# A change to a kernel

A Trainium2 kernel in raw Bass. Each change is traced through the code before it is run; then its result is given, and at the end why.

## The inputs

From the reference program:

~~~python
kernel_name = 'mk_macaron_d1_jaxref_r8_6b26a0'
_drawn_inputs = setup_inputs
def setup_inputs(seed: int=0):
    np.random.seed(seed)
    _w = jnp.asarray
    def _L0_attn_setup():
        import jax, jax.numpy as jnp
        import numpy as np
        HEADS = 8
        BLOCK = 32
        key = jax.random.key(seed)
        ks = jax.random.split(key, 4)
        b, n, d, f = (4, 512, 128, 128)
        x = jax.random.normal(ks[0], (b, n, d), dtype=jnp.float32)
        w_qkv = jax.random.normal(ks[1], (3 * d, d), dtype=jnp.float32) * d ** (-0.5)
        w_out = jax.random.normal(ks[2], (d, d), dtype=jnp.float32) * d ** (-0.5)
        b_out = jnp.zeros((d,), dtype=jnp.float32)
        proj = jax.random.normal(ks[3], (HEADS, d // HEADS, f), dtype=jnp.float32) * (d // HEADS) ** (-0.5)
        return {'x': x, 'w_qkv': w_qkv, 'w_out': w_out, 'b_out': b_out, 'proj': proj}
    _L0_attn_in = _L0_attn_setup()
    def _L0_ffn_setup():
        import jax, jax.numpy as jnp
        import numpy as np
        HIDDEN = 128
        INTER = 512
        key = jax.random.key(seed)
        k1, k2, k3, k4, k5 = jax.random.split(key, 5)
        hidden_states = jax.random.normal(k1, (4, 256, HIDDEN), dtype=jnp.float32)
        W1 = jax.random.normal(k2, (HIDDEN, INTER), dtype=jnp.float32) * (1.0 / np.sqrt(HIDDEN))
        b1 = jax.random.normal(k3, (INTER,), dtype=jnp.float32) * 0.02
        W2 = jax.random.normal(k4, (INTER, HIDDEN), dtype=jnp.float32) * (1.0 / np.sqrt(INTER))
        b2 = jax.random.normal(k5, (HIDDEN,), dtype=jnp.float32) * 0.02
        return {'hidden_states': hidden_states, 'W1': W1, 'b1': b1, 'W2': W2, 'b2': b2}
    _L0_ffn_in = _L0_ffn_setup()
    _d = {'L0_attn_x': _L0_attn_in['x'], 'L0_attn_w_qkv': _L0_attn_in['w_qkv'], 'L0_attn_w_out': _L0_attn_in['w_out'], 'L0_attn_b_out': _L0_attn_in['b_out'], 'L0_attn_proj': _L0_attn_in['proj'], 'L0_ffn_W1': _L0_ffn_in['W1'], 'L0_ffn_b1': _L0_ffn_in['b1'], 'L0_ffn_W2': _L0_ffn_in['W2'], 'L0_ffn_b2': _L0_ffn_in['b2']}
    _x0 = _d['L0_attn_x']
    _d['L0_attn_x'] = jax.random.normal(jax.random.fold_in(jax.random.key(seed), 1), (4, 512, 128), dtype=_x0.dtype)
    del _x0
    return _d
def setup_inputs(seed=0):
    import zlib
    import numpy as np
    out = dict(_drawn_inputs(seed))
    spreads = {'L0_attn_b_out': (0.0, 0.1)}
    factors = {'L0_attn_proj': 4.806, 'L0_ffn_b1': 5.173, 'L0_ffn_b2': 3.11}
    for name, (base, spread) in spreads.items():
        noise = np.random.default_rng([zlib.crc32(name.encode()), seed]).standard_normal(out[name].shape)
        drawn = base * np.exp(spread * noise) if base else spread * noise
        out[name] = jnp.asarray(drawn.astype(out[name].dtype))
    for name, factor in factors.items():
        out[name] = (out[name] * factor).astype(out[name].dtype)
    return out
~~~

## The kernel

This version passes the check below.

~~~python
from contextlib import ExitStack
import concourse.bass as bass
from concourse import mybir
F32 = mybir.dt.float32
F32R = mybir.dt.float32r
ALU = mybir.AluOpType
ACT = mybir.ActivationFunctionType
P = 128
D = 128
INTER = 512
NI = INTER // P
HEADS = 8
HD = D // HEADS
F = 128
BLOCK = 32
CHUNK = 512
NT = CHUNK // P
NB = P // BLOCK
VW = HD + 1
ROWS = 4 * HD
HALF = HEADS // 2
GROUP = 2
NG = HEADS // GROUP
FEAT_BUFS = 3
EPS = 1e-5
Z_EPS = 1e-8
def macaron_kernel(nc, x, w_qkv, w_out, b_out, proj, W1, b1, W2, b2, out):
    B, N, _ = x.shape
    NC = B * N // CHUNK
    x_chunks = x.rearrange("b n d -> (b n) d").rearrange("(c t p) d -> c p t d", p=P, t=NT)
    x_others = x.rearrange("b n d -> (b n) d")[CHUNK:, :].rearrange("(t p) d -> p t d", p=P)
    out_chunks = out.rearrange("b n d -> (b n) d").rearrange("(c t p) d -> c p t d", p=P, t=NT)
    with ExitStack() as ctx:
        def sb(name, shape, dt=F32):
            return ctx.enter_context(nc.sbuf_tensor(name, shape, dt))
        def sem(name):
            return ctx.enter_context(nc.semaphore(name))
        w1 = sb("w1", [P, INTER])
        w1_hi = sb("w1_hi", [P, INTER], F32R)
        w1_lo = sb("w1_lo", [P, INTER], F32R)
        w2 = sb("w2", [P, NI, D])
        wqkv_rows = sb("wqkv_rows", [P, 3, D])
        wqk_hi = sb("wqk_hi", [P, 2, D], F32R)
        wqk_lo = sb("wqk_lo", [P, 2, D], F32R)
        wv_hi = sb("wv_hi", [P, D], F32R)
        wv_lo = sb("wv_lo", [P, D], F32R)
        wout_rows = sb("wout_rows", [P, D])
        woutT = sb("woutT", [P, D])
        proj_rows = sb("proj_rows", [ROWS, HEADS, F])
        proj_round = sb("proj_round", [ROWS, HEADS, F], F32R)
        proj_packed = sb("proj_packed", [ROWS + 1, HEADS, F], F32R)
        b1_rows = sb("b1_rows", [NI, P])
        b1_cols = sb("b1_cols", [P, NI])
        b2_bc = sb("b2_bc", [P, D])
        b2_half = sb("b2_half", [P, D])
        bout_bc = sb("bout_bc", [P, D])
        ident = sb("ident", [P, P])
        minus_half = sb("minus_half", [P, NC * NT])
        minus_one = sb("minus_one", [P, 1])
        ones = sb("ones", [P, HEADS * 2 * CHUNK // P])
        x_in = sb("x_in", [P, NC, NT, D])
        x_b2 = sb("x_b2", [P, NC, NT, D])
        x1 = sb("x1", [P, NT, D])
        x1_bout = sb("x1_bout", [P, NT, D])
        x2 = sb("x2", [P, NT, D])
        x2_b2 = sb("x2_b2", [P, NT, D])
        x3 = sb("x3", [P, NT, D])
        tiles = [NC * NT, NT, NT]
        stats = [sb(f"stats{k}", [P, tiles[k], 6]) for k in range(3)]
        gap = [sb(f"gap{k}", [P, tiles[k]]) for k in range(3)]
        gap_sq = [sb(f"gap_sq{k}", [P, tiles[k]]) for k in range(3)]
        both = [sb(f"both{k}", [P, tiles[k], 2]) for k in range(3)]
        spread = [sb(f"spread{k}", [P, tiles[k]]) for k in range(3)]
        mean = [sb(f"mean{k}", [P, tiles[k]]) for k in range(3)]
        var_eps = [sb(f"var_eps{k}", [P, tiles[k]]) for k in range(3)]
        rstd = [sb(f"rstd{k}", [P, tiles[k]]) for k in range(3)]
        xn = [sb(f"xn{k}", [P, tiles[k], D]) for k in range(3)]
        xnT_hi = [sb(f"xnT_hi{k}", [P, tiles[k] * P], F32R) for k in range(3)]
        xnT_lo = [sb(f"xnT_lo{k}", [P, tiles[k] * P], F32R) for k in range(3)]
        hidden = [sb(f"hidden{k}", [P, NI, CHUNK]) for k in range(2)]
        qk_hi = sb("qk_hi", [P, 2, CHUNK], F32R)
        qk_lo = sb("qk_lo", [P, 2, CHUNK], F32R)
        qk_packed = sb("qk_packed", [ROWS + 1, HEADS, 2, CHUNK], F32R)
        expo = sb("expo", [P, 2, 2, CHUNK])
        feat = sb("feat", [P, FEAT_BUFS, 2, CHUNK])
        scores_sb = sb("scores_sb", [P, 2, GROUP, NT, BLOCK])
        v_blocks = sb("v_blocks", [P, NT, HEADS, NB, VW])
        z = sb("z", [P, 2, HALF, NB])
        z_inv = sb("z_inv", [P, 2, HALF, NB])
        attn = sb("attn", [P, NB, HEADS, HD])
        attnT = sb("attnT", [P, NT, NB, BLOCK])
        wide = [ctx.enter_context(nc.psum_tensor(f"wide{i}", [P, 2, CHUNK], F32)) for i in range(2)]
        S = ctx.enter_context(nc.psum_tensor("S", [P, CHUNK], F32))[:, :]
        O = ctx.enter_context(nc.psum_tensor("O", [P, CHUNK], F32))[:, :]
        X = [ctx.enter_context(nc.psum_tensor(f"X{i}", [P, CHUNK], F32))[:, :] for i in range(2)]
        w_loaded = [sem(f"w_loaded{i}") for i in range(9)]
        x_first = sem("x_first")
        x_rest = sem("x_rest")
        qk_moved = [sem(f"qk_moved{g}") for g in range(2)]
        stored = sem("stored")
        pool_set = sem("pool_set")
        w1_hi_ready = sem("w1_hi_ready")
        w_act = sem("w_act")
        consts = sem("consts")
        w_turned = sem("w_turned")
        w_split = sem("w_split")
        turned = [sem(f"turned{k}") for k in range(3)]
        hidden_sum = [sem(f"hidden_sum{k}") for k in range(2)]
        y_sum = [sem(f"y_sum{k}") for k in range(2)]
        qk_sum = sem("qk_sum")
        v_sum = sem("v_sum")
        t_sum = sem("t_sum")
        scored = sem("scored")
        mixed = sem("mixed")
        attn_turned = sem("attn_turned")
        out_sum = sem("out_sum")
        exp_done = sem("exp_done")
        scores_out = sem("scores_out")
        xn_hi = [sem(f"xn_hi{k}") for k in range(3)]
        hidden_ready = [sem(f"hidden_ready{k}") for k in range(2)]
        q_hi_ready = sem("q_hi_ready")
        v_ready = sem("v_ready")
        attnT_ready = sem("attnT_ready")
        stat_part = [sem(f"stat_part{k}") for k in range(3)]
        xn_ready = [sem(f"xn_ready{k}") for k in range(3)]
        xn_lo = [sem(f"xn_lo{k}") for k in range(3)]
        feat_ready = sem("feat_ready")
        z_part = sem("z_part")
        attn_ready = sem("attn_ready")
        x1_ready = sem("x1_ready")
        x2_ready = sem("x2_ready")
        x3_ready = sem("x3_ready")
        k_hi_ready = sem("k_hi_ready")
        qk_lo_ready = sem("qk_lo_ready")
        rstd_ready = [sem(f"rstd_ready{k}") for k in range(3)]
        x_b2_ready = sem("x_b2_ready")
        x1_bout_ready = sem("x1_bout_ready")
        x2_b2_ready = sem("x2_b2_ready")
        W_W1, W_QKV, W_B1, W_W2, W_PROJ, W_OUT, W_BOUT, W_B2, W_ONES = range(9)
        def wait(eng, semaphore, count):
            if not isinstance(count, int) or count > 0:
                eng.wait_ge(semaphore, count)
        TILES = [slice(0, NT // 2), slice(NT // 2, NT)]
        TOKENS = [slice(0, CHUNK // 2), slice(CHUNK // 2, CHUNK)]
        LAST_BANKS = [X[1], S]
        LAST_SUM_BANKS = [wide[0][:, 0, :], wide[0][:, 1, :], wide[1][:, 0, :], wide[1][:, 1, :]]
        FIRST_NORM_BANKS = [None, X[0], O, S]
        FIRST_SUM_BANKS = [O, S, wide[0][:, 0, :], wide[0][:, 1, :]]
        block = ctx.enter_context(nc.Block())
        def schedule(eng, step):
            step(0, ahead=True, ffn_b=False)
            with eng.Fori(1, NC - 1) as c:
                step(c, ahead=True, ffn_b=True)
            step(NC - 1, ahead=False, ffn_b=True)
        @block.sync
        def _(sp):
            def move_qk(c):
                def spread_rows(source, g, first):
                    heads = slice(g * HALF, (g + 1) * HALF)
                    for r in (first, first + 2 * HD):
                        sp.dma_start(qk_packed[r:r + HD, heads, :, :].bitcast(F32),
                                     source[g * HALF * HD:(g + 1) * HALF * HD, :, :].bitcast(F32)
                                     ).then_inc(qk_moved[g], 16)
                wait(sp, q_hi_ready, c + 1)
                wait(sp, k_hi_ready, c + 1)
                spread_rows(qk_hi, 0, 0)
                wait(sp, qk_lo_ready, 2 * c + 2)
                spread_rows(qk_lo, 0, HD)
                spread_rows(qk_hi, 1, 0)
                spread_rows(qk_lo, 1, HD)
            def store(c):
                wait(sp, x3_ready, c + 1)
                sp.dma_start(out_chunks[c], x3[:, :, :]).then_inc(stored, 16)
            def step(c, ahead, ffn_b):
                if ahead:
                    move_qk(c + 1)
                if ffn_b:
                    store(c - 1)
            sp.dma_start(x_in[:, 0, :, :], x_chunks[0]).then_inc(x_first, 16)
            sp.dma_start(w1[:, :], W1).then_inc(w_loaded[W_W1], 16)
            sp.dma_start(wqkv_rows[:, :, :], w_qkv.rearrange("(s r) d -> r s d", s=3)).then_inc(w_loaded[W_QKV], 16)
            sp.dma_start(b2_bc[:, :], b2.rearrange("(a d) -> a d", a=1).broadcast_to([P, D])).then_inc(w_loaded[W_B2], 16)
            sp.dma_start(wout_rows[:, :], w_out).then_inc(w_loaded[W_OUT], 16)
            sp.dma_start(w2[:, :, :], W2.rearrange("(i p) d -> p i d", p=P)).then_inc(w_loaded[W_W2], 16)
            for r in range(0, ROWS, HD):
                sp.dma_start(proj_rows[r:r + HD, :, :], proj.rearrange("h d f -> d h f")).then_inc(w_loaded[W_PROJ], 16)
            sp.dma_start(x_in[:, 1:, :, :].rearrange("p c t d -> p (c t) d"), x_others).then_inc(x_rest, 16)
            sp.wait_ge(consts, 2)
            sp.dma_start(qk_packed[ROWS:ROWS + 1, :, :, :].bitcast(F32), ones[:, :]).then_inc(w_loaded[W_ONES], 16)
            sp.dma_start(proj_packed[ROWS:ROWS + 1, :, :].bitcast(F32), ones[0:HEADS * F // (HEADS * 2 * CHUNK // P), :]
                         ).then_inc(w_loaded[W_ONES], 16)
            sp.dma_start(bout_bc[:, :], b_out.rearrange("(a d) -> a d", a=1).broadcast_to([P, D])).then_inc(w_loaded[W_BOUT], 16)
            move_qk(0)
            schedule(sp, step)
            for g in range(2):
                sp.wait_ge(x3_ready, NC + g)
                sp.dma_start(out_chunks[NC - 1][:, TILES[g], :], x3[:, TILES[g], :]).then_inc(stored, 16)
            sp.wait_ge(stored, 16 * (NC + 1))
        @block.tensor
        def _(pe):
            def turn_normed(k, c, bank, tiles=slice(0, NT)):
                first = NT * c if k == 0 else 0
                for t in range(tiles.start, tiles.stop):
                    wait(pe, xn_ready[k], NT * c + t + 1)
                    mm = pe.transpose(bank[:, t * P:(t + 1) * P], xn[k][:, first + t, :], ident[:, :])
                mm.then_inc(turned[k], 1)
            def split_product(bank, w_hi, w_lo, k, tokens=slice(0, CHUNK)):
                pe.matmul(bank, w_hi, xnT_hi[k][:, tokens], start=True, stop=False)
                pe.matmul(bank, w_lo, xnT_hi[k][:, tokens], start=False, stop=False)
                return pe.matmul(bank, w_hi, xnT_lo[k][:, tokens], start=False, stop=True)
            def ffn_up(k, c, i, bank, tokens=None):
                cols = slice(i * P, (i + 1) * P)
                if tokens is None:
                    tokens = bass.ds(c * CHUNK, CHUNK) if k == 0 else slice(0, CHUNK)
                split_product(bank, w1_hi[:, cols], w1_lo[:, cols], 2 * k, tokens).then_inc(hidden_sum[k], 1)
            def ffn_down(k, call, i, bank, tiles=slice(0, NT)):
                wait(pe, hidden_ready[k], NI * call + i + 1)
                for t in range(tiles.start, tiles.stop):
                    mm = pe.matmul(bank[:, t * D:(t + 1) * D], hidden[k][:, i, t * P:(t + 1) * P], w2[:, i, :],
                                   start=(i == 0 and t == tiles.start),
                                   stop=(i == NI - 1 and t == tiles.stop - 1))
                if i == NI - 1:
                    mm.then_inc(y_sum[k], 1)
            def qk_product(tokens=slice(0, CHUNK)):
                for s in range(2):
                    mm = split_product(wide[0][:, s, tokens], wqk_hi[:, s, :], wqk_lo[:, s, :], 1, tokens)
                    if tokens.stop == CHUNK:
                        mm.then_inc(qk_sum, 1)
            def v_product():
                for t in range(NT):
                    bank, tokens = wide[1][:, 0, t * D:(t + 1) * D], slice(t * P, (t + 1) * P)
                    pe.matmul(bank, xnT_hi[1][:, tokens], wv_hi[:, :], start=True, stop=False)
                    pe.matmul(bank, xnT_hi[1][:, tokens], wv_lo[:, :], start=False, stop=False)
                    mm = pe.matmul(bank, xnT_lo[1][:, tokens], wv_hi[:, :], start=False, stop=True)
                mm.then_inc(v_sum, 1)
            def feature_product(c, h):
                for s in range(2):
                    mm = pe.matmul(wide[h % 2][:, s, :], proj_packed[:, h, :], qk_packed[:, h, s, :],
                                   start=True, stop=True)
                mm.then_inc(t_sum, 1)
            def first_features(c):
                wait(pe, qk_moved[0], 4 * 16 * (c + 1))
                feature_product(c, 0)
                wait(pe, v_ready, NB * (c + 1))
                feature_product(c, 1)
            def score(c, h):
                wait(pe, feat_ready, HEADS * c + h + 1)
                if h and h % GROUP == 0:
                    wait(pe, scores_out, NG * c + h // GROUP)
                for t in range(NT):
                    for j in range(NB):
                        tok = slice(t * P + j * BLOCK, t * P + (j + 1) * BLOCK)
                        col = ((h % GROUP) * NT + t) * BLOCK
                        mm = pe.matmul(S[j * BLOCK:(j + 1) * BLOCK, col:col + BLOCK],
                                       feat[:, h % FEAT_BUFS, 1, tok], feat[:, h % FEAT_BUFS, 0, tok],
                                       start=True, stop=True)
                mm.then_inc(scored, 1)
            def mix(c, g):
                wait(pe, scores_out, NG * c + g + 1)
                for hh in range(GROUP):
                    h = g * GROUP + hh
                    col = (h % HALF) * NB * VW
                    for t in range(NT):
                        mm = pe.matmul(O[t * BLOCK:(t + 1) * BLOCK, col:col + NB * VW],
                                       scores_sb[:, g % 2, hh, t, :],
                                       v_blocks[:, t, h, :, :].rearrange("p j w -> p (j w)"),
                                       start=True, stop=True)
                mm.then_inc(mixed, 1)
            def turn_attn(c, bank):
                wait(pe, attn_ready, 2 * c + 2)
                for j in range(NB):
                    mm = pe.transpose(bank[:, j * P:(j + 1) * P],
                                      attn[:, j, :, :].rearrange("p h d -> p (h d)"), ident[:, :])
                mm.then_inc(attn_turned, 1)
            def out_product(c, bank):
                wait(pe, attnT_ready, c + 1)
                for t in range(NT):
                    mm = pe.matmul(bank[:, t * D:(t + 1) * D],
                                   attnT[:, t, :, :].rearrange("p j q -> p (j q)"), woutT[:, :],
                                   start=True, stop=True)
                mm.then_inc(out_sum, 1)
            def step(c, ahead, ffn_b):
                if ahead:
                    wait(pe, xn_lo[0], c + 3)
                    ffn_up(0, c + 1, 0, X[0])
                    ffn_up(0, c + 1, 1, X[1])
                if ffn_b:
                    turn_normed(2, c - 1, O)
                if ahead:
                    wait(pe, hidden_ready[0], NI * (c + 2) + 1)
                    ffn_up(0, c + 1, 2, X[0])
                wait(pe, feat_ready, HEADS * c + 1)
                feature_product(c, 2)
                if ahead:
                    wait(pe, hidden_ready[0], NI * (c + 2) + 2)
                    ffn_up(0, c + 1, 3, X[1])
                else:
                    wait(pe, xn_lo[2], c)
                    ffn_up(1, c - 1, 0, X[0])
                    ffn_up(1, c - 1, 1, X[1])
                wait(pe, feat_ready, HEADS * c + 2)
                feature_product(c, 3)
                score(c, 0)
                score(c, 1)
                if ahead:
                    wait(pe, hidden_ready[0], NI * (c + 2) + 3)
                    ffn_down(0, c + 2, 0, X[0])
                    ffn_down(0, c + 2, 1, X[0])
                else:
                    wait(pe, hidden_ready[1], NI * (c - 1) + 1)
                    ffn_up(1, c - 1, 2, X[0])
                wait(pe, feat_ready, HEADS * c + 3)
                wait(pe, qk_moved[1], 4 * 16 * (c + 1))
                feature_product(c, 4)
                score(c, 2)
                if ahead:
                    ffn_down(0, c + 2, 2, X[0])
                    ffn_down(0, c + 2, 3, X[0])
                else:
                    wait(pe, hidden_ready[1], NI * (c - 1) + 2)
                    ffn_up(1, c - 1, 3, X[1])
                wait(pe, feat_ready, HEADS * c + 4)
                feature_product(c, 5)
                score(c, 3)
                if ffn_b:
                    wait(pe, xn_lo[2], c)
                mix(c, 0)
                if not ahead:
                    wait(pe, hidden_ready[1], NI * (c - 1) + 3)
                    ffn_down(1, c - 1, 0, X[0])
                wait(pe, feat_ready, HEADS * c + 5)
                feature_product(c, 6)
                score(c, 4)
                mix(c, 1)
                if ahead and ffn_b:
                    ffn_up(1, c - 1, 0, X[1])
                if not ahead:
                    ffn_down(1, c - 1, 1, X[0])
                wait(pe, feat_ready, HEADS * c + 6)
                feature_product(c, 7)
                score(c, 5)
                if ahead:
                    wait(pe, x1_ready, c + 3)
                    if ffn_b:
                        ffn_up(1, c - 1, 1, X[0])
                score(c, 6)
                if ahead:
                    if ffn_b:
                        wait(pe, hidden_ready[1], NI * (c - 1) + 1)
                    turn_normed(1, c + 1, X[1])
                    if ffn_b:
                        wait(pe, hidden_ready[1], NI * (c - 1) + 2)
                        ffn_up(1, c - 1, 2, X[0])
                score(c, 7)
                if ahead:
                    wait(pe, feat_ready, HEADS * c + 7)
                    wait(pe, xn_hi[1], c + 3)
                    wait(pe, xn_lo[1], c + 3)
                    qk_product()
                wait(pe, attn_ready, 2 * c + 1)
                mix(c, 2)
                mix(c, 3)
                if ahead and ffn_b:
                    ffn_up(1, c - 1, 3, X[1])
                    ffn_down(1, c - 1, 0, S)
                    wait(pe, hidden_ready[1], NI * (c - 1) + 3)
                turn_attn(c, X[0] if ahead else X[1])
                if ahead:
                    wait(pe, feat_ready, HEADS * c + 8)
                    v_product()
                out_product(c, O)
                if ahead:
                    first_features(c + 1)
                    if ffn_b:
                        for i in range(1, NI):
                            ffn_down(1, c - 1, i, S)
                else:
                    ffn_down(1, c - 1, 2, X[0])
                    ffn_down(1, c - 1, 3, X[0])
            pe.wait_ge(consts, 1)
            pe.wait_ge(w_loaded[W_B1], 16)
            pe.transpose(S[:, 0:NI], b1_rows[:, :], ident[0:NI, 0:NI]).then_inc(w_turned, 1)
            for g in range(2):
                turn_normed(0, 0, X[g], TILES[g])
            pe.wait_ge(w_loaded[W_QKV], 16)
            for s in range(3):
                pe.transpose(wide[1][:, 0, s * D:(s + 1) * D], wqkv_rows[:, s, :], ident[:, :])
            pe.wait_ge(w_loaded[W_OUT], 16)
            pe.transpose(wide[1][:, 0, 3 * D:4 * D], wout_rows[:, :], ident[:, :]).then_inc(w_turned, 1)
            pe.wait_ge(w_split, 1)
            pe.wait_ge(w_loaded[W_W2], 16)
            for g in range(2):
                wait(pe, xn_lo[0], g + 1)
                for i in range(NI):
                    if g == 1:
                        wait(pe, hidden_ready[0], i + 1)
                    ffn_up(0, 0, i, FIRST_SUM_BANKS[i][:, TOKENS[g]], TOKENS[g])
            for g in range(2):
                for i in range(NI):
                    ffn_down(0, g, i, X[g], TILES[g])
            for g in range(2):
                turn_normed(1, 0, FIRST_SUM_BANKS[g], TILES[g])
            pe.wait_ge(w_split, 8)
            for g in range(2):
                wait(pe, xn_hi[1], g + 1)
                wait(pe, xn_lo[1], g + 1)
                qk_product(TOKENS[g])
            v_product()
            for c in range(1, NC):
                turn_normed(0, c, FIRST_NORM_BANKS[c])
            pe.wait_ge(w_split, 9)
            pe.wait_ge(w_act, 4)
            pe.wait_ge(w_loaded[W_ONES], 32)
            pe.wait_ge(consts, 7)
            first_features(0)
            schedule(pe, step)
            for g in range(2):
                turn_normed(2, NC - 1, LAST_BANKS[g], TILES[g])
            for g in range(2):
                wait(pe, xn_lo[2], NC + g)
                for i in range(NI):
                    if g == 1:
                        wait(pe, hidden_ready[1], NI * (NC - 1) + i + 1)
                    ffn_up(1, NC - 1, i, LAST_SUM_BANKS[i][:, TOKENS[g]], TOKENS[g])
            for g in range(2):
                for i in range(NI):
                    ffn_down(1, NC - 1 + g, i, LAST_BANKS[g], TILES[g])
        @block.scalar
        def _(act):
            def normed_hi(k, call, bank, tokens=slice(0, CHUNK)):
                wait(act, turned[k], call + 1)
                nc.scalar.copy(xnT_hi[k][:, tokens], bank).then_inc(xn_hi[k], 1)
            def relu(k, call, i, bank, tokens=slice(0, CHUNK)):
                wait(act, hidden_sum[k], NI * call + i + 1)
                nc.scalar.activation(hidden[k][:, i, tokens], bank, ACT.Relu,
                                     bias=b1_cols[:, i:i + 1]).then_inc(hidden_ready[k], 1)
            def exp(c, h):
                wait(act, t_sum, HEADS * c + h + 1)
                wait(act, feat_ready, HEADS * c + h - 1)
                nc.scalar.activation(expo[:, h % 2, :, :], wide[h % 2][:, :, :], ACT.Exp,
                                     bias=minus_one[:, 0:1]).then_inc(exp_done, 1)
            def scores_copy(c, g):
                wait(act, scored, HEADS * c + GROUP * (g + 1))
                wait(act, mixed, NG * c + g - 1)
                nc.scalar.copy(scores_sb[:, g % 2, :, :, :].rearrange("p h t q -> p (h t q)"),
                               S[:, 0:GROUP * NT * BLOCK]).then_inc(scores_out, 1)
            def q_hi_copy(c):
                wait(act, qk_sum, 2 * c + 1)
                for g in range(2):
                    wait(act, qk_moved[g], 4 * 16 * c)
                nc.scalar.copy(qk_hi[:, 0, :], wide[0][:, 0, :]).then_inc(q_hi_ready, 1)
            def v_copy(c):
                wait(act, v_sum, c + 1)
                wait(act, mixed, NG * c)
                for j in range(NB):
                    rows = slice(j * BLOCK, (j + 1) * BLOCK)
                    nc.scalar.copy(v_blocks[rows, :, :, j, 0:HD].rearrange("p t h d -> p (t h) d"),
                                   wide[1][rows, 0, :].rearrange("p (th d) -> p th d", d=HD)).then_inc(v_ready, 1)
            def attn_copy(c, bank):
                wait(act, attn_turned, c + 1)
                wait(act, out_sum, c)
                nc.scalar.copy(attnT[:, :, :, :].rearrange("p t j q -> p j t q"),
                               bank.rearrange("p (j t q) -> p j t q", j=NB, t=NT)).then_inc(attnT_ready, 1)
            def step(c, ahead, ffn_b):
                if ahead:
                    relu(0, c + 2, 0, X[0])
                    relu(0, c + 2, 1, X[1])
                if ffn_b:
                    normed_hi(2, c - 1, O)
                exp(c, 2)
                if ahead:
                    relu(0, c + 2, 2, X[0])
                else:
                    relu(1, c - 1, 0, X[0])
                exp(c, 3)
                if ahead:
                    relu(0, c + 2, 3, X[1])
                else:
                    relu(1, c - 1, 1, X[1])
                scores_copy(c, 0)
                exp(c, 4)
                if not ahead:
                    relu(1, c - 1, 2, X[0])
                exp(c, 5)
                if not ahead:
                    relu(1, c - 1, 3, X[1])
                scores_copy(c, 1)
                exp(c, 6)
                if ahead and ffn_b:
                    relu(1, c - 1, 0, X[1])
                exp(c, 7)
                scores_copy(c, 2)
                if ahead:
                    if ffn_b:
                        relu(1, c - 1, 1, X[0])
                    normed_hi(1, c + 2, X[1])
                    if ffn_b:
                        relu(1, c - 1, 2, X[0])
                scores_copy(c, 3)
                if ahead:
                    q_hi_copy(c + 1)
                    if ffn_b:
                        relu(1, c - 1, 3, X[1])
                attn_copy(c, X[0] if ahead else X[1])
                if ahead:
                    v_copy(c + 1)
                    exp(c + 1, 0)
                    exp(c + 1, 1)
            act.dma_start(b1_rows[:, :], b1.rearrange("(i p) -> i p", p=P)).then_inc(w_loaded[W_B1], 16)
            act.wait_ge(pool_set, 1)
            nc.scalar.mul(minus_one[:, :], minus_half[:, 0:1], 2.0).then_inc(w_act, 1)
            act.wait_ge(w_loaded[W_W1], 16)
            nc.scalar.copy(w1_hi[:, :], w1[:, :]).then_inc(w1_hi_ready, 1)
            act.wait_ge(w_turned, 1)
            nc.scalar.copy(b1_cols[:, :], S[:, 0:NI]).then_inc(w_act, 1)
            for g in range(2):
                normed_hi(0, g, X[g][:, TOKENS[g]], TOKENS[g])
            act.wait_ge(w_act, 2)
            for g in range(2):
                for i in range(NI):
                    relu(0, g, i, FIRST_SUM_BANKS[i][:, TOKENS[g]], TOKENS[g])
            act.wait_ge(w_loaded[W_PROJ], 16 * 4)
            nc.scalar.copy(proj_round[:, :, :], proj_rows[:, :, :]).then_inc(w_act, 1)
            nc.scalar.copy(proj_packed[0:2 * HD, :, :], proj_rows[0:2 * HD, :, :]).then_inc(w_act, 1)
            for g in range(2):
                normed_hi(1, g, FIRST_SUM_BANKS[g][:, TOKENS[g]], TOKENS[g])
            q_hi_copy(0)
            act.wait_ge(consts, 7)
            v_copy(0)
            for c in range(1, NC):
                normed_hi(0, c + 1, FIRST_NORM_BANKS[c], slice(c * CHUNK, (c + 1) * CHUNK))
            exp(0, 0)
            exp(0, 1)
            schedule(act, step)
            for g in range(2):
                normed_hi(2, NC - 1 + g, LAST_BANKS[g][:, TOKENS[g]], TOKENS[g])
            for g in range(2):
                for i in range(NI):
                    relu(1, NC - 1 + g, i, LAST_SUM_BANKS[i][:, TOKENS[g]], TOKENS[g])
        @block.vector
        def _(dve):
            def norm_stats(k, n, src, tiles=slice(0, NT)):
                norm_parts(k, src, tiles)
                norm_join(k, n, tiles)
            def norm_parts(k, src, tiles):
                for t in range(tiles.stop - tiles.start):
                    bn = nc.vector.bn_stats(stats[k][:, tiles.start + t, :], src[:, t, :])
                bn.then_inc(stat_part[k], 1)
            def norm_join(k, n, tiles):
                base = 4 * n
                even, odd = stats[k][:, tiles, 0:3], stats[k][:, tiles, 3:6]
                wait(dve, stat_part[k], base + 1)
                nc.vector.tensor_tensor(gap[k][:, tiles], even[:, :, 1], odd[:, :, 1], ALU.subtract)
                nc.vector.tensor_tensor(both[k][:, tiles, :], even[:, :, 1:3], odd[:, :, 1:3], ALU.add).then_inc(stat_part[k], 1)
                wait(dve, stat_part[k], base + 2)
                nc.vector.tensor_tensor(gap_sq[k][:, tiles], gap[k][:, tiles], gap[k][:, tiles], ALU.mult)
                nc.vector.tensor_scalar(mean[k][:, tiles], both[k][:, tiles, 0], 0.5, None, ALU.mult)
                nc.vector.tensor_scalar(spread[k][:, tiles], both[k][:, tiles, 1], 1.0 / D, EPS, ALU.mult, ALU.add).then_inc(stat_part[k], 1)
                wait(dve, stat_part[k], base + 3)
                nc.vector.scalar_tensor_tensor(out=var_eps[k][:, tiles], in0=gap_sq[k][:, tiles], scalar=0.25,
                                               in1=spread[k][:, tiles], op0=ALU.mult, op1=ALU.add).then_inc(stat_part[k], 1)
            def norm_apply(k, src, tiles=slice(0, NT)):
                for t in range(tiles.start, tiles.stop):
                    nc.vector.tensor_scalar(xn[k][:, t, :], src[:, t - tiles.start, :], mean[k][:, t:t + 1],
                                            rstd[k][:, t:t + 1], ALU.subtract, ALU.mult).then_inc(xn_ready[k], 1)
            def normed_lo(k, call, bank, tokens=slice(0, CHUNK)):
                wait(dve, xn_hi[k], call + 1)
                nc.vector.tensor_tensor(xnT_lo[k][:, tokens], bank, xnT_hi[k][:, tokens].bitcast(F32),
                                        ALU.subtract).then_inc(xn_lo[k], 1)
            def feature(c, h):
                wait(dve, exp_done, HEADS * c + h + 1)
                wait(dve, scored, HEADS * c + h + 1 - FEAT_BUFS if h >= FEAT_BUFS else HEADS * c)
                nc.vector.scalar_tensor_tensor(
                    out=feat[:, h % FEAT_BUFS, :, :], in0=expo[:, h % 2, :, :], scalar=1.0,
                    in1=wide[h % 2][:, :, :], op0=ALU.min, op1=ALU.max).then_inc(feat_ready, 1)
            def divide(c, half):
                n = HALF
                sums = O[:, 0:n * NB * VW].rearrange("p (h j w) -> p h j w", h=n, j=NB)
                wait(dve, mixed, NG * c + 2 * (half + 1))
                nc.vector.tensor_scalar(z[:, half, :, :], sums[:, :, :, HD], Z_EPS, None,
                                        ALU.add).then_inc(z_part, 1)
                wait(dve, z_part, 4 * c + 2 * half + 1)
                nc.vector.reciprocal(z_inv[:, half, :, :], z[:, half, :, :]).then_inc(z_part, 1)
                wait(dve, z_part, 4 * c + 2 * half + 2)
                wait(dve, attn_turned, c)
                nc.vector.tensor_tensor(
                    attn[:, :, n * half:n * (half + 1), :].rearrange("p j h d -> p h j d"),
                    sums[:, :, :, 0:HD],
                    z_inv[:, half, :, :].rearrange("p h (j a) -> p h j a", a=1).broadcast_to([P, n, NB, HD]),
                    ALU.mult).then_inc(attn_ready, 1)
            def step(c, ahead, ffn_b):
                feature(c, 1)
                if ffn_b:
                    normed_lo(2, c - 1, O)
                for h in range(2, 6):
                    feature(c, h)
                if ahead:
                    ffn_a_residual(c + 1)
                    norm_stats(1, c + 2, x1)
                feature(c, 6)
                if ahead:
                    wait(dve, rstd_ready[1], c + 3)
                    norm_apply(1, x1)
                else:
                    divide(c, 0)
                feature(c, 7)
                if ahead:
                    normed_lo(1, c + 2, X[1])
                    divide(c, 0)
                    qk_parts(c + 1)
                divide(c, 1)
                attn_residual(c, ffn_b)
                if ahead:
                    feature(c + 1, 0)
                    wait(dve, rstd_ready[2], c + 1)
                    norm_apply(2, x2)
                    if ffn_b:
                        ffn_b_residual(c - 1, S)
            def attn_residual(c, ffn_b):
                wait(dve, out_sum, c + 1)
                wait(dve, x1_bout_ready, c + 1)
                if ffn_b:
                    wait(dve, x2_b2_ready, c)
                nc.vector.tensor_tensor(x2[:, :, :], x1_bout[:, :, :], O.rearrange("p (t d) -> p t d", d=D),
                                        ALU.add).then_inc(x2_ready, 1)
                wait(dve, x2_ready, c + 1)
                norm_stats(2, c, x2)
            def ffn_a_residual(c):
                wait(dve, y_sum[0], c + 2)
                wait(dve, x1_bout_ready, c)
                add_half(x1, x_b2[:, c, :, :], X[0], x1_ready)
                wait(dve, x1_ready, c + 2)
            def ffn_b_residual(c, bank):
                wait(dve, y_sum[1], c + 1)
                wait(dve, x2_b2_ready, c + 1)
                wait(dve, stored, 16 * c)
                add_half(x3, x2_b2, bank, x3_ready)
            def add_half(dst, src, bank, ready, tiles=slice(0, NT)):
                nc.vector.scalar_tensor_tensor(out=dst[:, tiles, :],
                                               in0=bank.rearrange("p (t d) -> p t d", d=D)[:, tiles, :],
                                               scalar=0.5, in1=src[:, tiles, :], op0=ALU.mult,
                                               op1=ALU.add).then_inc(ready, 1)
            def qk_parts(c):
                wait(dve, qk_sum, 2 * c + 2)
                for g in range(2):
                    wait(dve, qk_moved[g], 4 * 16 * c)
                nc.vector.tensor_copy(qk_hi[:, 1, :], wide[0][:, 1, :]).then_inc(k_hi_ready, 1)
                for s, ready in ((0, q_hi_ready), (1, k_hi_ready)):
                    wait(dve, ready, c + 1)
                    nc.vector.tensor_tensor(qk_lo[:, s, :], wide[0][:, s, :], qk_hi[:, s, :].bitcast(F32),
                                            ALU.subtract).then_inc(qk_lo_ready, 1)
            dve.wait_ge(x_first, 16)
            norm_stats(0, 0, x_in[:, 0, :, :])
            dve.wait_ge(w1_hi_ready, 1)
            nc.vector.tensor_tensor(w1_lo[:, :], w1[:, :], w1_hi[:, :].bitcast(F32), ALU.subtract).then_inc(w_split, 1)
            for g in range(2):
                dve.wait_ge(rstd_ready[0], g + 1)
                norm_apply(0, x_in[:, 0, TILES[g], :], TILES[g])
            for g in range(2):
                normed_lo(0, g, X[g][:, TOKENS[g]], TOKENS[g])
            dve.wait_ge(w_turned, 2)
            turned_w = wide[1][:, 0, :].rearrange("p (s c) -> p s c", c=D)
            for s in range(2):
                nc.vector.tensor_copy(wqk_hi[:, s, :].rearrange("p (g d h) -> p g d h", g=2, h=HALF),
                                      turned_w[:, s, :].rearrange("p (g h d) -> p g d h", g=2, h=HALF)).then_inc(w_split, 1)
            nc.vector.tensor_copy(wv_hi[:, :], turned_w[:, 2, :]).then_inc(w_split, 1)
            dve.wait_ge(w_split, 4)
            for s in range(2):
                nc.vector.tensor_tensor(wqk_lo[:, s, :].rearrange("p (g d h) -> p g d h", g=2, h=HALF),
                                        turned_w[:, s, :].rearrange("p (g h d) -> p g d h", g=2, h=HALF),
                                        wqk_hi[:, s, :].rearrange("p (g d h) -> p g d h", g=2, h=HALF).bitcast(F32),
                                        ALU.subtract).then_inc(w_split, 1)
            nc.vector.tensor_tensor(wv_lo[:, :], turned_w[:, 2, :], wv_hi[:, :].bitcast(F32),
                                    ALU.subtract).then_inc(w_split, 1)
            nc.vector.tensor_copy(woutT[:, :], turned_w[:, 3, :]).then_inc(w_split, 1)
            dve.wait_ge(x_rest, 16)
            others, x_in_others = slice(NT, NC * NT), x_in[:, 1:, :, :].rearrange("p c t d -> p (c t) d")
            norm_stats(0, 1, x_in_others, others)
            dve.wait_ge(x_b2_ready, 2)
            for g in range(2):
                dve.wait_ge(y_sum[0], g + 1)
                add_half(x1, x_b2[:, 0, :, :], X[g], x1_ready, TILES[g])
                dve.wait_ge(x1_ready, g + 1)
                norm_parts(1, x1[:, TILES[g], :], TILES[g])
                if g == 1:
                    dve.wait_ge(rstd_ready[1], 1)
                    norm_apply(1, x1[:, TILES[0], :], TILES[0])
                norm_join(1, g, TILES[g])
            dve.wait_ge(rstd_ready[1], 2)
            norm_apply(1, x1[:, TILES[1], :], TILES[1])
            for g in range(2):
                normed_lo(1, g, FIRST_SUM_BANKS[g][:, TOKENS[g]], TOKENS[g])
            dve.wait_ge(w_act, 3)
            nc.vector.tensor_tensor(proj_packed[2 * HD:ROWS, :, :], proj_rows[2 * HD:ROWS, :, :],
                                    proj_round[2 * HD:ROWS, :, :].bitcast(F32), ALU.subtract).then_inc(w_split, 1)
            dve.wait_ge(rstd_ready[0], 3)
            norm_apply(0, x_in[:, 1, :, :], slice(NT, 2 * NT))
            qk_parts(0)
            norm_apply(0, x_in[:, 2:, :, :].rearrange("p c t d -> p (c t) d"), slice(2 * NT, NC * NT))
            for c in range(1, NC):
                normed_lo(0, c + 1, FIRST_NORM_BANKS[c], slice(c * CHUNK, (c + 1) * CHUNK))
            dve.wait_ge(x_b2_ready, NC + 1)
            feature(0, 0)
            schedule(dve, step)
            for g in range(2):
                dve.wait_ge(rstd_ready[2], NC + g)
                norm_apply(2, x2[:, TILES[g], :], TILES[g])
            for g in range(2):
                normed_lo(2, NC - 1 + g, LAST_BANKS[g][:, TOKENS[g]], TOKENS[g])
            ffn_b_residual(NC - 2, X[0])
            dve.wait_ge(x2_b2_ready, NC)
            dve.wait_ge(stored, 16 * (NC - 1))
            for g in range(2):
                dve.wait_ge(y_sum[1], NC + g)
                add_half(x3, x2_b2, LAST_BANKS[g], x3_ready, TILES[g])
        @block.gpsimd
        def _(pool):
            def reciprocal_root(k, tiles=slice(0, NT)):
                nc.gpsimd.tensor_tensor(rstd[k][:, tiles], var_eps[k][:, tiles], minus_half[:, tiles], ALU.pow).then_inc(rstd_ready[k], 1)
            def add_bout(c):
                wait(pool, x1_ready, c + 2)
                wait(pool, x2_ready, c)
                nc.gpsimd.tensor_tensor(x1_bout[:, :, :], x1[:, :, :],
                                        bout_bc[:, :].rearrange("p (a d) -> p a d", a=1).broadcast_to([P, NT, D]),
                                        ALU.add).then_inc(x1_bout_ready, 1)
            def add_b2(c):
                nc.gpsimd.tensor_tensor(x2_b2[:, :, :], x2[:, :, :],
                                        b2_half[:, :].rearrange("p (a d) -> p a d", a=1).broadcast_to([P, NT, D]),
                                        ALU.add).then_inc(x2_b2_ready, 1)
            def step(c, ahead, ffn_b):
                if ffn_b:
                    add_b2(c - 1)
                if ahead:
                    wait(pool, stat_part[1], 4 * (c + 3))
                    reciprocal_root(1)
                    wait(pool, stat_part[2], 4 * (c + 1))
                    reciprocal_root(2)
                    add_bout(c + 1)
                    if ffn_b:
                        wait(pool, x3_ready, c)
            nc.gpsimd.memset(minus_half[:, :], -0.5).then_inc(pool_set, 1)
            nc.gpsimd.memset(ident[:, :], 0.0).then_inc(pool_set, 1)
            pool.wait_ge(pool_set, 2)
            nc.gpsimd.affine_select(out=ident[:, :], in_=ident[:, :], compare_op=ALU.not_equal, fill=1.0,
                                    base=0, pattern=[[-1, P]], channel_multiplier=1).then_inc(consts, 1)
            nc.gpsimd.memset(ones[:, :], 1.0).then_inc(consts, 1)
            pool.wait_ge(stat_part[0], 4)
            for g in range(2):
                reciprocal_root(0, TILES[g])
            def add_b2_to_x(c):
                nc.gpsimd.tensor_tensor(x_b2[:, c, :, :], x_in[:, c, :, :],
                                        b2_half[:, :].rearrange("p (a d) -> p a d", a=1).broadcast_to([P, NT, D]),
                                        ALU.add).then_inc(x_b2_ready, 1)
            pool.wait_ge(w_loaded[W_B2], 16)
            nc.gpsimd.tensor_scalar(b2_half[:, :], b2_bc[:, :], 0.5, None, ALU.mult).then_inc(x_b2_ready, 1)
            pool.wait_ge(x_b2_ready, 1)
            pool.wait_ge(x_first, 16)
            add_b2_to_x(0)
            nc.gpsimd.memset(v_blocks[:, :, :, :, :], 0.0).then_inc(consts, 1)
            pool.wait_ge(consts, 3)
            for j in range(NB):
                nc.gpsimd.memset(v_blocks[j * BLOCK:(j + 1) * BLOCK, :, :, j, HD:VW], 1.0).then_inc(consts, 1)
                pool.wait_ge(consts, 4 + j)
            for g in range(2):
                pool.wait_ge(stat_part[1], 4 * (g + 1))
                reciprocal_root(1, TILES[g])
            pool.wait_ge(stat_part[0], 8)
            reciprocal_root(0, slice(NT, NC * NT))
            pool.wait_ge(x_rest, 16)
            for c in range(1, NC):
                add_b2_to_x(c)
            pool.wait_ge(w_loaded[W_BOUT], 16)
            add_bout(0)
            schedule(pool, step)
            pool.wait_ge(stat_part[2], 4 * NC)
            for g in range(2):
                reciprocal_root(2, TILES[g])
            pool.wait_ge(x3_ready, NC - 1)
            add_b2(NC - 1)
_INS = ['L0_attn_x', 'L0_attn_w_qkv', 'L0_attn_w_out', 'L0_attn_b_out', 'L0_attn_proj',
        'L0_ffn_W1', 'L0_ffn_b1', 'L0_ffn_W2', 'L0_ffn_b2']
def kernel(**inputs):
    import numpy as _np
    import concourse.bacc as _bacc
    from concourse import mybir as _mybir
    from concourse.bass_utils import run_bass_kernel_spmd as _run
    nc = _bacc.Bacc("TRN2", target_bir_lowering=False, num_devices=1)
    arrays, args = {}, []
    for name in _INS:
        a = _np.ascontiguousarray(inputs[name])
        arrays[f"in_{name}_dram"] = a
        args.append(nc.dram_tensor(f"in_{name}_dram", a.shape, _mybir.dt.from_np(a.dtype), kind="ExternalInput").ap())
    shape = inputs['L0_attn_x'].shape
    args.append(nc.dram_tensor("out_0_dram", shape, _mybir.dt.from_np(_np.dtype("float32")), kind="ExternalOutput").ap())
    macaron_kernel(nc, *args)
    r = _run(nc, [arrays], core_ids=[0])
    return r.results[0]["out_0_dram"]
~~~

## The check

Each version is built for the chip and then run in the instruction-level simulator with its race detector on. The run must end, and the outputs must be finite and agree with the reference within bounds. A version can fail by a data race, a semaphore race, a deadlock, NaN or inf, wrong values, a read of memory that it has not written, or a refusal by the build. The simulator fills memory that was never written with NaN and refuses most reads of bytes that still belong to an earlier tile.

## Change 1, to the kernel above

~~~diff
--- before.py
+++ after.py
@@ -84,6 +84,8 @@
         expo = sb("expo", [P, 2, 2, CHUNK])
         feat = sb("feat", [P, FEAT_BUFS, 2, CHUNK])
         scores_sb = sb("scores_sb", [P, 2, GROUP, NT, BLOCK])
+        v_rows = sb("v_rows", [P, NT, HEADS, HD])
+        own_block = sb("own_block", [P, NB])
         v_blocks = sb("v_blocks", [P, NT, HEADS, NB, VW])
         z = sb("z", [P, 2, HALF, NB])
         z_inv = sb("z_inv", [P, 2, HALF, NB])
@@ -120,6 +122,8 @@
         hidden_ready = [sem(f"hidden_ready{k}") for k in range(2)]
         q_hi_ready = sem("q_hi_ready")
         v_ready = sem("v_ready")
+        v_spread = sem("v_spread")
+        own_block_set = sem("own_block_set")
         attnT_ready = sem("attnT_ready")
         stat_part = [sem(f"stat_part{k}") for k in range(3)]
         xn_ready = [sem(f"xn_ready{k}") for k in range(3)]
@@ -241,7 +245,7 @@
             def first_features(c):
                 wait(pe, qk_moved[0], 4 * 16 * (c + 1))
                 feature_product(c, 0)
-                wait(pe, v_ready, NB * (c + 1))
+                wait(pe, v_ready, c + 1)
                 feature_product(c, 1)
             def score(c, h):
                 wait(pe, feat_ready, HEADS * c + h + 1)
@@ -257,6 +261,8 @@
                 mm.then_inc(scored, 1)
             def mix(c, g):
                 wait(pe, scores_out, NG * c + g + 1)
+                if g == 0:
+                    wait(pe, v_spread, c + 1)
                 for hh in range(GROUP):
                     h = g * GROUP + hh
                     col = (h % HALF) * NB * VW
@@ -451,11 +457,8 @@
                 nc.scalar.copy(qk_hi[:, 0, :], wide[0][:, 0, :]).then_inc(q_hi_ready, 1)
             def v_copy(c):
                 wait(act, v_sum, c + 1)
-                wait(act, mixed, NG * c)
-                for j in range(NB):
-                    rows = slice(j * BLOCK, (j + 1) * BLOCK)
-                    nc.scalar.copy(v_blocks[rows, :, :, j, 0:HD].rearrange("p t h d -> p (t h) d"),
-                                   wide[1][rows, 0, :].rearrange("p (th d) -> p th d", d=HD)).then_inc(v_ready, 1)
+                wait(act, v_spread, c)
+                nc.scalar.copy(v_rows[:, :, :, :].rearrange("p t h d -> p (t h d)"), wide[1][:, 0, :]).then_inc(v_ready, 1)
             def attn_copy(c, bank):
                 wait(act, attn_turned, c + 1)
                 wait(act, out_sum, c)
@@ -525,7 +528,6 @@
             for g in range(2):
                 normed_hi(1, g, FIRST_SUM_BANKS[g][:, TOKENS[g]], TOKENS[g])
             q_hi_copy(0)
-            act.wait_ge(consts, 7)
             v_copy(0)
             for c in range(1, NC):
                 normed_hi(0, c + 1, FIRST_NORM_BANKS[c], slice(c * CHUNK, (c + 1) * CHUNK))
@@ -649,6 +651,9 @@
                     wait(dve, ready, c + 1)
                     nc.vector.tensor_tensor(qk_lo[:, s, :], wide[0][:, s, :], qk_hi[:, s, :].bitcast(F32),
                                             ALU.subtract).then_inc(qk_lo_ready, 1)
+            dve.wait_ge(consts, 1)
+            nc.vector.tensor_reduce(own_block[:, :], ident.rearrange("p (j q) -> p j q", j=NB),
+                                    mybir.AxisListType.X, ALU.add).then_inc(own_block_set, 1)
             dve.wait_ge(x_first, 16)
             norm_stats(0, 0, x_in[:, 0, :, :])
             dve.wait_ge(w1_hi_ready, 1)
@@ -727,6 +732,15 @@
                 nc.gpsimd.tensor_tensor(x2_b2[:, :, :], x2[:, :, :],
                                         b2_half[:, :].rearrange("p (a d) -> p a d", a=1).broadcast_to([P, NT, D]),
                                         ALU.add).then_inc(x2_b2_ready, 1)
+            def spread_v(c):
+                wait(pool, v_ready, c + 1)
+                wait(pool, mixed, NG * c)
+                shape = [P, NT * HEADS, NB, HD]
+                nc.gpsimd.tensor_tensor(
+                    v_blocks[:, :, :, :, 0:HD].rearrange("p t h j d -> p (t h) j d"),
+                    v_rows[:, :, :, :].rearrange("p t h (a d) -> p (t h) a d", a=1).broadcast_to(shape),
+                    own_block[:, :].rearrange("p (a j b) -> p a j b", a=1, b=1).broadcast_to(shape),
+                    ALU.mult).then_inc(v_spread, 1)
             def step(c, ahead, ffn_b):
                 if ffn_b:
                     add_b2(c - 1)
@@ -736,6 +750,7 @@
                     wait(pool, stat_part[2], 4 * (c + 1))
                     reciprocal_root(2)
                     add_bout(c + 1)
+                    spread_v(c + 1)
                     if ffn_b:
                         wait(pool, x3_ready, c)
             nc.gpsimd.memset(minus_half[:, :], -0.5).then_inc(pool_set, 1)
@@ -767,6 +782,9 @@
             pool.wait_ge(stat_part[0], 8)
             reciprocal_root(0, slice(NT, NC * NT))
             pool.wait_ge(x_rest, 16)
+            pool.wait_ge(consts, 7)
+            pool.wait_ge(own_block_set, 1)
+            spread_v(0)
             for c in range(1, NC):
                 add_b2_to_x(c)
             pool.wait_ge(w_loaded[W_BOUT], 16)
~~~

### Trace

1. Hunks in order.
   - Adds `v_rows` [128, 4, 8, 16] and `own_block` [128, 4] in SBUF.
   - Adds semaphores `v_spread` and `own_block_set`.
   - `first_features` waits for `v_ready` at `c + 1`, formerly `NB * (c + 1)`.
   - `mix` waits for `v_spread` at `c + 1` when `g == 0`.
   - `v_copy` becomes one copy from `wide[1][:, 0, :]` to `v_rows`; its wait on `mixed` goes and a wait on `v_spread` at `c` comes.
   - The scalar prologue loses `act.wait_ge(consts, 7)`.
   - The vector queue begins with a wait on `consts` and a `tensor_reduce` of `ident` into `own_block`.
   - The Pool queue gains `spread_v`, called in the prologue for 0 and in `step` for `c + 1`.

2. Space. `v_rows` is 4*8*16*4 = 2048 bytes a partition and `own_block` 16. The largest existing items are `qk_packed` 32768, `xnT_hi` plus `xnT_lo` 24576, `hidden` 16384, `x_in` plus `x_b2` 16384, `feat` 12288, `xn` 12288 and the three proj tensors 12288; with the rest the sum is about 187 KB, and about 189 KB after the change. The usable size is about 208 KiB (212992 bytes), so more than 20 KB remain. Two more semaphores stay below the 256 on the core, of which some are reserved.

3. `own_block`. The input is `ident.rearrange("p (j q) -> p j q", j=NB)`, shape [128, 4, 32], reduced over the innermost axis into [128, 4]. Partition p has a single 1 at column p, so `own_block[p, j]` is 1 for j = p // 32, else 0. That is the mask the removed loop applied with `rows = slice(j * BLOCK, (j + 1) * BLOCK)`. The output is fp32, so no narrow accumulation arises. Is the call well formed? `ident` is a tensor handle, not an indexed view, whereas the other SBUF views here begin with `[:, :]`; the documented form `tensor.rearrange(...)` on a tensor covers it. The positional order out, in, axis, op is not settled by any printed line; a small doubt stays.

4. Is `ident` written before the reduce? `affine_select` increments `consts` to 1, and it is the first increment of `consts`. `dve.wait_ge(consts, 1)` therefore follows the diagonal fill. The next `consts` increment comes from the `ones` memset on the same Pool queue, and GpSimd is a strict FIFO queue per core by the Trainium skill's PSUM and TensorE pages. The Pool lines up to that point wait only on `pool_set`, which Pool itself raises, so the vector queue cannot be stuck here. The next vector instructions write `stats[0]` and touch neither `own_block` nor `ident`.

5. `v_copy`. `wide[1][:, 0, :]` is [128, 512], with columns t*128 + h*16 + d, since `wv_hi` is an unpermuted copy of `turned_w[:, 2, :]`. `v_rows` flattened as `p (t h d)` has the same order. The read is ordered after `v_product` by `wait(act, v_sum, c + 1)`. The next writer of the bank is `feature_product(c, 1)`, after `wait(pe, v_ready, c + 1)`; one increment per call now gives 1, 2, 3, 4 for c = 0..3, so the new count matches.

6. Is `v_rows` overwritten while Pool reads it? `v_copy(c)` waits `v_spread` at c, raised by `spread_v(c - 1)`. For c = 0 `wait` skips a zero count; for c = 1 it is 1, for c = 3 it is 3. Closed by `wait(act, v_spread, c)`.

7. `spread_v` operands. The output `v_blocks[:, :, :, :, 0:HD]` has t step 544, h step 68, j step 17 and d step 1; t and h merge (8*68 = 544), giving [128, 32, 4, 16]. `v_rows` gives [128, 32, 1, 16] broadcast over j; `own_block` gives [128, 1, 4, 1] broadcast over (t h) and d. All three have three free dims and fp32, and all lie in SBUF, so Pool touches no PSUM. Repeats occur only in sources. Partitions come from dim 0. The product is v in the own block and a zero elsewhere, v being finite, so the contents match the old ones up to the sign of zero.

8. Who writes the remaining bytes of `v_blocks`? The memset raises `consts` to 3, the four ones-memsets to 4..7 on column HD. Pool waits `consts` 7 and `own_block_set` 1 before `spread_v(0)`, so the zero memset cannot land after the product. The ones column is not touched, since the output slice ends at HD. PE also keeps its own `pe.wait_ge(consts, 7)`, so dropping the scalar one loses nothing there; the scalar engine no longer writes `v_blocks`.

9. Reads by `mix`. `mix(c, 0)` waits `v_spread` at c + 1; groups 1 to 3 follow on the same PE queue. `spread_v` runs for 0 in the prologue and 1, 2, 3 in steps 0, 1, 2, so the value reaches 4 = NC, and `mix(3, 0)` waits for 4. The reverse hazard: `spread_v(c + 1)` waits `mixed` at 4(c + 1), raised by `mix(c, 3)`, whose matmuls read the blocks last. It also orders successive Pool writes of `v_blocks`.

10. Does the removed `wait(act, mixed, NG * c)` protect anything else? Later scalar writes include `expo` (guarded by `feat_ready`) and `scores_sb`, where `scores_copy` waits `mixed` at `NG * c + g - 1` itself: for g = 0 of chunk 1 that is 3, meaning group 2, the last reader of half 0; `hidden`, `xnT_hi` and `qk_hi` have their own waits on `hidden_sum`, `turned`, and `qk_sum` with `qk_moved`. `attnT` is guarded by `out_sum`. Nothing is left bare.

11. Deadlock in the prologue. Pool now stops at `spread_v(0)` before `add_b2_to_x(1..3)` and `add_bout(0)`. Does `v_copy(0)` need either? It needs `v_sum` 1, hence `qk_product`, hence `xn_hi[1]`, `xn_lo[1]` and `w_split` 8. The vector path to those waits `x_b2_ready` 2 and `rstd_ready[1]` 2, both raised earlier by Pool; `q_hi_copy(0)` needs only `qk_sum`. The vector wait `x_b2_ready` at `NC + 1` stands after `normed_lo(1, ...)` and `qk_parts(0)`, and PE reaches `v_product` without it. No cycle.

12. Deadlock in a step, c = 1. Before `spread_v(2)` Pool has already waited `stat_part[2]` at 8, which follows `out_sum` 2, and on PE `out_product(1, O)` is issued after `v_product()`. So `v_sum` 3 comes without further work from Pool, and `v_copy(2)` needs `v_spread` 2, raised by `spread_v(1)` in step 0. Then `mixed` 8 is already reached. PE needs `v_spread` 3 only at `mix(2, 0)` in the next step. Pool reaches `wait(pool, x3_ready, 1)` afterwards as before; `ffn_b_residual(0, S)` depends on `x2_b2_ready` 2? Its argument is c - 1 = 0, so the count is 1, raised by `add_b2(0)` at the start of this step. Closed. In step 0 the same holds without the x3 wait, and in step 3 no spread is issued.

13. Pool timing and neighbours. `add_bout` before and `add_b2` after `spread_v` use other buffers. The vector engine may share the read port with this instruction, but the Trainium skill describes that as blocking, not as damage.

14. Forecast. No fault was found. The riskiest new access is the Pool write of `v_blocks` for the next chunk while PE may still mix; it is closed by `wait(pool, mixed, NG * c)` with c the chunk being written, and the read by `wait(pe, v_spread, c + 1)`. The remaining doubt is the builder's acceptance of the reduce call and the bare `ident.rearrange`. The version is expected to pass.

Verdict before the run: it passes the check (chance of passing: 86 in 100).

### Result

The version passed the check. It also gave the right result on a Trainium2 chip.

## Why change 1 passed

A near version failed with a data race:

~~~text
RaceCondition: Serialization hazard (Pool instruction with Q7 core 2 reading SBUF partitions 32-47 then Pool instruction with Q7 core 0 reading SBUF partitions 32-47): the earlier instruction is Pool instruction #21 and engine Pool is only synchronized with Pool instructions through #20 when the current instruction issues; two Q7 cores both reading, or both writing, the same 16 SBUF partitions at the same time can corrupt data and hang the Pool engine (seen on trn2 hardware). Make the Pool engine wait for the earlier instruction's completion before it issues the current one.
Earlier instruction:
[cut]
~~~

From that version to this one (the hunks that bear on the fault; 12 others are left out):

~~~diff
--- before.py
+++ after.py
@@ -731,7 +736,10 @@
                 wait(pool, v_ready, c + 1)
                 wait(pool, mixed, NG * c)
-                for j in range(NB):
-                    rows = slice(j * BLOCK, (j + 1) * BLOCK)
-                    nc.gpsimd.tensor_copy(v_blocks[rows, :, :, j, 0:HD], v_rows[rows, :, :, :]).then_inc(v_spread, 1)
+                shape = [P, NT * HEADS, NB, HD]
+                nc.gpsimd.tensor_tensor(
+                    v_blocks[:, :, :, :, 0:HD].rearrange("p t h j d -> p (t h) j d"),
+                    v_rows[:, :, :, :].rearrange("p t h (a d) -> p (t h) a d", a=1).broadcast_to(shape),
+                    own_block[:, :].rearrange("p (a j b) -> p a j b", a=1, b=1).broadcast_to(shape),
+                    ALU.mult).then_inc(v_spread, 1)
             def step(c, ahead, ffn_b):
                 if ffn_b:
~~~

The change could most easily have broken on Pool, where `spread_v` now fills `v_blocks`. The near version did it with four copies on row slices: `nc.gpsimd.tensor_copy(v_blocks[rows, :, :, j, 0:HD], v_rows[rows, :, :, :])`.

The Q7 cores are counted from an operand's start partition, so for rows starting at 32, core 0 reads partitions 32-47. In an instruction starting at 0 over all 128 partitions, core 2 reads 32-47. The message names this pair: core 2 in the earlier instruction, core 0 in the later one, with Pool synchronized only through the one before. The earlier one is likely the full-width `reciprocal_root(0, slice(NT, NC * NT))` ahead of `spread_v(0)`; the printed ids do not settle it. The rule comes from the message and the settled core count: two cores must not read, or write, the same 16 partitions at once.

In this version the single `tensor_tensor` on `v_blocks[:, :, :, :, 0:HD]` starts at partition 0, and `own_block` selects each block. Its core map equals that of its full-width neighbours. The older row memsets do start at 32, 64 and 96, but each is followed by `pool.wait_ge(consts, 4 + j)`. The order against the readers is held by `wait(pool, mixed, NG * c)` and `wait(pe, v_spread, c + 1)`.

The trace in hindsight. The forecast was right. 

Steps 7 and 9 decided it: legal operands and the order between `spread_v` and `mix`. Recounted: step 544 is 8*4*17, space after the change about 189 KB, `v_spread` reaches 4.

The gap is in step 13. It cleared the Pool neighbours because they "use other buffers", but the near version failed on two cores sharing 16 partitions, which needs a look at start partitions. Step 7 had the fact, full partitions from dim 0, without using it. The near version's fault is absent here because all of `spread_v`'s operands start at 0.

The open doubt of step 3, the `tensor_reduce` argument order and bare `ident.rearrange`, is settled by the build and the right values.

To carry over. When work moves to Pool, compare the start partition of each new Pool instruction with that of its unwaited Pool neighbours: where both read, or both write, overlapping partition ranges, different starts put different Q7 cores on the same 16 partitions, and need a completion wait or an explicit drain, or one full-width instruction beside full-width neighbours.
